# A change to a kernel

A Trainium2 kernel in Tile for eight cores. Each change is traced through the code before it is run; then its result is given, and at the end why.

## The inputs

From the reference program:

~~~python
kernel_name = 'mk_vit_tower_postln_d1_tok_img768_r4_d61e68'
~~~

The reference program's inputs, by name, type and shape, before any split over the cores:

~~~text
x: bfloat16 [64, 224, 224, 3]
L0_tok_W: bfloat16 [192, 768]
L0_tok_b: bfloat16 [192]
L0_tok_cls_token: bfloat16 [1, 1, 192]
L0_tok_pos_embed: bfloat16 [1, 197, 192]
L0_attn_w_in: bfloat16 [768, 192]
L0_attn_w_conv: bfloat16 [384, 1, 4]
L0_attn_w_xproj: bfloat16 [33, 384]
L0_attn_w_dt: bfloat16 [384, 1]
L0_attn_b_dt: bfloat16 [384]
L0_attn_a_log: bfloat16 [384, 16]
L0_attn_d_param: bfloat16 [384]
L0_attn_w_out: bfloat16 [192, 384]
L0_ffn_W_qkv: bfloat16 [576, 192]
L0_ffn_b_qkv: bfloat16 [576]
L0_ffn_W_gate: bfloat16 [8, 192]
L0_ffn_b_gate: bfloat16 [8]
L0_ffn_A: bfloat16 [8, 16, 192]
L0_ffn_B_lora: bfloat16 [8, 576, 16]
L0_ffn_W_proj: bfloat16 [192, 192]
L0_ffn_b_proj: bfloat16 [192]
~~~

## The kernel

This version passes the check below. Parts that the changes do not touch are left out, as marked.

~~~python
from concourse import mybir
BF = mybir.dt.bfloat16
F32 = mybir.dt.float32
F16 = mybir.dt.float16
F32R = mybir.dt.float32r
AL = mybir.AluOpType
AF = mybir.ActivationFunctionType
AX = mybir.AxisListType
NIMG = 8
T = 197
TP = 198
KA, KB = 116, 82
SHIFT = 24.0
QS = (0, 98)
KW = (98, 99)
def input_shard_spec():
    return {"x": (("core_a", "core_b", "hbm"), None, None, None)}
def kernel(tc, ins, outs):
    nc = tc.nc
    out = outs[0]
    mm, tr = nc.tensor.matmul, nc.tensor.transpose
    V, S, G = nc.vector, nc.scalar, nc.gpsimd
    from contextlib import ExitStack
    with ExitStack() as st:
        cp = st.enter_context(tc.sbuf_pool(name="cp", bufs=1))
        wk = st.enter_context(tc.sbuf_pool(name="wk", bufs=2))
        w4 = st.enter_context(tc.sbuf_pool(name="w4", bufs=4))
        pu = st.enter_context(tc.psum_pool(name="pu", bufs=2))
        py = st.enter_context(tc.psum_pool(name="py", bufs=1))
# ... lines 30 to 32 left out
        def psf(p, n):
            t = pm.tile([128, 512], F32, name="mm", tag="mm")
            return t[:p, :n]
        def psb(p, n):
            t = pm.tile([128, 1024], BF, name="mb", tag="mm")
            return t[:p, :n]
        def psh(p, n):
            t = pm.tile([128, 1024], F16, name="mh", tag="mm")
            return t[:p, :n]
        x = ins["x"]
        xts = {}
        def load_x(b):
            for h in range(2):
                t = wk.tile([98, 768], BF, name="xt", tag="xt", bufs=4)
                src = x[b, h * 112:(h + 1) * 112, :, :].rearrange("(i r) (j w) c -> i j r (w c)", r=16, w=16)
                for i in range(7):
                    nc.sync.dma_start(out=t[i * 14:(i + 1) * 14, :].rearrange("p (r q) -> p r q", r=16), in_=src[i])
                xts[b, h] = t
        wtok = ld.tile([96, 2, 768], BF, name="wtok")
        nc.sync.dma_start(out=wtok[:], in_=ins["L0_tok_W"].rearrange("(m p) k -> p m k", p=96))
        load_x(0)
        pos = ld.tile([99, 2, 192], BF, name="pos")
        for h in range(2):
            nc.gpsimd.dma_start(out=pos[:, h, :], in_=ins["L0_tok_pos_embed"][0, QS[h]:QS[h] + 99, :])
        tokb = ld.tile([96, 2], BF, name="tokb")
        nc.gpsimd.dma_start(out=tokb[:], in_=ins["L0_tok_b"].rearrange("(m p) -> p m", p=96))
        clsT = ld.tile([96, 2], BF, name="clsT")
        nc.gpsimd.dma_start(out=clsT[:], in_=ins["L0_tok_cls_token"][0, 0, :].rearrange("(m p) -> p m", p=96))
        win = ld.tile([128, 6, 192], BF, name="win")
        nc.sync.dma_start(out=win[:], in_=ins["L0_attn_w_in"].rearrange("(j p) k -> p j k", p=128))
        wcv = ld.tile([128, 3, 4], BF, name="wcv")
        nc.sync.dma_start(out=wcv[:], in_=ins["L0_attn_w_conv"].rearrange("(j p) o k -> p j (o k)", p=128))
        wxp = ld.tile([33, 384], BF, name="wxp")
        nc.sync.dma_start(out=wxp[:], in_=ins["L0_attn_w_xproj"][:, :])
        wdtb = ld.tile([128, 3], BF, name="wdtb")
        nc.sync.dma_start(out=wdtb[:], in_=ins["L0_attn_w_dt"].rearrange("(j p) o -> p (j o)", p=128))
        bdt = cp.tile([128, 3], BF, name="bdt")
        nc.sync.dma_start(out=bdt[:], in_=ins["L0_attn_b_dt"].rearrange("(j p) -> p j", p=128))
        alog = ld.tile([128, 3, 16], BF, name="alog")
        nc.sync.dma_start(out=alog[:], in_=ins["L0_attn_a_log"].rearrange("(j p) n -> p j n", p=128))
        dpar = ld.tile([128, 3], BF, name="dpar")
        nc.sync.dma_start(out=dpar[:], in_=ins["L0_attn_d_param"].rearrange("(j p) -> p j", p=128))
        load_x(1)
        wout = ld.tile([96, 2, 384], BF, name="wout")
        nc.sync.dma_start(out=wout[:], in_=ins["L0_attn_w_out"].rearrange("(m p) k -> p m k", p=96))
        wqkv = ld.tile([96, 6, 192], BF, name="wqkv")
        nc.sync.dma_start(out=wqkv[:], in_=ins["L0_ffn_W_qkv"].rearrange("(m p) k -> p m k", p=96))
        wg = ld.tile([8, 192], BF, name="wg")
        nc.sync.dma_start(out=wg[:], in_=ins["L0_ffn_W_gate"][:, :])
        la = ld.tile([128, 192], BF, name="la")
        nc.sync.dma_start(out=la[:], in_=ins["L0_ffn_A"].rearrange("n r d -> (n r) d"))
        lb = ld.tile([96, 6, 8, 16], BF, name="lb")
        for j in range(6):
            nc.sync.dma_start(out=lb[:, j], in_=ins["L0_ffn_B_lora"][:, j * 96:(j + 1) * 96, :].rearrange("n p r -> p n r"))
        wpj = ld.tile([96, 2, 192], BF, name="wpj")
        nc.sync.dma_start(out=wpj[:], in_=ins["L0_ffn_W_proj"].rearrange("(m p) k -> p m k", p=96))
        ones = ld.tile([128, 128], BF, name="ones")
        V.memset(ones[:], 1.0)
        ident = cp.tile([128, 128], BF, name="ident")
        G.affine_select(out=ident[:], in_=ones[:], pattern=[[-1, 128]], compare_op=AL.is_equal, fill=0.0, base=0, channel_multiplier=1)
        identf = cp.tile([128, 128], F32, name="identf")
        V.tensor_copy(identf[:], ident[:])
        identh = cp.tile([128, 128], F16, name="identh")
        V.tensor_copy(identh[:], ident[:])
        identr = cp.tile([128, 128], F32R, name="identr")
        V.tensor_copy(identr[:], ident[:])
        identc = cp.tile([128, 96], BF, name="identc")
        V.memset(identc[96:128], 0.0)
        V.tensor_copy(identc[:96], ident[:96, :96])
        mhalf = cp.tile([128, 2], F32, name="mhalf")
        V.memset(mhalf[:], -0.5)
        sht = cp.tile([128, 1], F32, name="sht")
        V.memset(sht[:], -SHIFT)
        wtr = ld.tile([96, 2, 768], BF, name="wtr")
# ... lines 107 to 109 left out
        wtT = cp.tile([128, 6, 192], BF, name="wtT")
# ... lines 111 to 117 left out
        posT = cp.tile([96, 2, T], F32, name="posT")
        ps = psb(96, 400).rearrange("p (m t) -> p m t", m=2)
# ... lines 120 to 122 left out
        tokbf = cp.tile([96, 2], F32, name="tokbf")
# ... lines 124 to 127 left out
        wcvf = ld.tile([128, 3, 4], F32, name="wcvf")
        V.tensor_copy(wcvf[:], wcv[:])
        dgC = cp.tile([128, 3, 4, 128], F32R, name="dgC")
# ... lines 131 to 133 left out
        wiT = cp.tile([128, 2, 768], BF, name="wiT")
# ... lines 135 to 141 left out
        wdt = cp.tile([128, 3], F32, name="wdt")
        V.tensor_copy(wdt[:], wdtb[:])
        onesh = cp.tile([33, 128], F16, name="onesh")
        V.memset(onesh[:], 1.0)
        wxf = cp.tile([128, 3, 80], F32R, name="wxf")
        V.tensor_scalar(wxf[:], ones[:, 0:80].unsqueeze(1).to_broadcast([128, 3, 80]), 0.0, None, op0=AL.mult)
        ps = psb(128, 108).rearrange("p (j k) -> p j k", j=3)
# ... lines 149 to 153 left out
        amat = cp.tile([128, 3, 16], F32, name="amat")
        S.activation(amat[:], alog[:], AF.Exp)
        V.tensor_scalar(amat[:], amat[:], -1.0, None, op0=AL.mult)
        dparf = cp.tile([128, 3], F32, name="dparf")
        V.tensor_copy(dparf[:], dpar[:])
        dgD = cp.tile([128, 3, 128], F32R, name="dgD")
        for j in range(3):
            V.tensor_scalar(dgD[:, j, :], ident[:], dparf[:, j:j + 1], None, op0=AL.mult)
        xT = [cp.tile([128, 6, 2, T], BF, name=f"xT{p}") for p in range(1)]
        ab = [cp.tile([128, 2, 4, TP], F32, name=f"ab{p}") for p in range(3)]
        h1T = [cp.tile([128, 2, T], F16, name=f"h1T{p}") for p in range(3)]
# ... lines 165 to 171 left out
        hhs = [cp.tile([128, 2, 2, TP], BF, name=f"hh{p}") for p in range(3)]
        hls = [cp.tile([128, 2, 2, TP], BF, name=f"hl{p}") for p in range(3)]
# ... lines 174 to 176 left out
        x0r = [cp.tile([128, 2, 4 + TP], F32R, name=f"x0r{p}") for p in range(2)]
        for t in x0r:
            V.tensor_scalar(t[:, :, 0:4], ones[:, 0:8].rearrange("p (a b) -> p a b", a=2), 0.0, None, op0=AL.mult)
        Mp = [[cp.tile([128, 16, k], F16, name=f"M{p}{k}") for k in (KA, KB)] for p in range(4)]
        dTp = [cp.tile([128, 4, 384], F16, name=f"dT{p}") for p in range(2)]
# ... lines 182 to 186 left out
        W = {}
        def late_setup():
            woT = cp.tile([128, 3, 192], F32R, name="woT")
# ... lines 190 to 196 left out
            wq = cp.tile([128, 2, 2, 12, 32], BF, name="wq")
            wv = cp.tile([128, 2, 12, 17], BF, name="wv")
# ... lines 199 to 201 left out
            blq = cp.tile([128, 2, 12, 32], BF, name="blq")
            blv = cp.tile([128, 12, 17], BF, name="blv")
# ... lines 204 to 228 left out
            wga = cp.tile([128, 2, 136], BF, name="wga")
# ... lines 230 to 232 left out
            for m in range(2):
                tr(ps[:, m, 0:8], wg[:, m * 96:(m + 1) * 96], ident[:8, :8])
                tr(ps[:, m, 8:136], la[:, m * 96:(m + 1) * 96], ident[:])
            S.copy(wga[:96], ps)
            yield
            wpT = cp.tile([96, 2, 192], BF, name="wpT")
            ps = psb(96, 384).rearrange("p (m k) -> p m k", m=2)
            for m in range(2):
                for j in range(2):
                    tr(ps[:, m, j * 96:(j + 1) * 96], wpj[:, j, m * 96:(m + 1) * 96], ident[:96, :96])
            S.copy(wpT[:], ps)
            rI = cp.tile([128, 192], BF, name="rI")
            G.memset(rI[96:128], 0.0)
            G.memset(rI[:96, 0:96], 0.0)
            G.tensor_copy(rI[:96, 96:192], ident[:96, :96])
            nc.sync.dma_start(out=rI[96:97, :], in_=ins["L0_ffn_b_proj"].rearrange("(o n) -> o n", o=1))
            W.update(wq=wq, wv=wv, blq=blq, blv=blv, wga=wga, wpT=wpT, rI=rI)
            yield
        def fl(ap):
            return ap.rearrange("p b t -> p (b t)")
        def front(p, r):
            halves = [(bb, h) for bb in range(2) for h in range(2)]
            pend = None
            for bb, h in halves:
                xt = xts[2 * p + bb, h]
                if pend is not None:
                    pend()
                ps = psb(128, 588).rearrange("p (k t) -> p k t", k=6)
                for k in range(6):
                    tr(ps[:, k, :], xt[:, k * 128:(k + 1) * 128], ident[:98, :98])
                dst = xT[0][:, :, bb, 1 + h * 98:1 + h * 98 + 98]
                pend = (lambda d=dst, q=ps: S.copy(d, q))
                yield
            pend()
            if p < 3:
                load_x(2 * p + 2)
                load_x(2 * p + 3)
            yield
            hh, hl = hhs[p % 3], hls[p % 3]
            r.update(hh=hh, hl=hl)
            def embed(m):
                ps = psf(96, 394)
                for k in range(6):
                    mm(ps, wtT[:, k, m * 96:(m + 1) * 96], xT[0][:, k].rearrange("p b t -> p (b t)"), start=(k == 0), stop=(k == 5))
                return ps
            def hadd(m, ps):
                hf = wk.tile([96, 2, T], F32, name="hf", tag="th", bufs=2)
                V.tensor_tensor(hf[:], ps.rearrange("p (b t) -> p b t", b=2), posT[:, m:m + 1, :].to_broadcast([96, 2, T]), op=AL.add)
                return hf
            def hsplit(m, hf):
                S.copy(hh[:96, m, :, 0:T], hf[:])
                G.tensor_tensor(hl[:96, m, :, 0:T], hf[:], hh[:96, m, :, 0:T], op=AL.subtract)
            e0 = embed(0)
            yield
            f0 = hadd(0, e0)
            e1 = embed(1)
            yield
            hsplit(0, f0)
            f1 = hadd(1, e1)
            yield
            hsplit(1, f1)
            yield
            yield from mamba_in(p, r)
        def inproj(r, c):
            ps = psf(128, 2 * TP)
            i = 0
            for m in range(2):
                for t in (r["hh"], r["hl"]):
                    mm(ps, wiT[:, m, c * 128:(c + 1) * 128], fl(t[:, m]), start=(i == 0), stop=(i == 3))
                    i += 1
            return ps
        def silu(dst, ps):
            th = wk.tile([128, 2 * TP], F32, name="th", tag="th", bufs=2)
            S.activation(th[:], ps, AF.Tanh)
            V.scalar_tensor_tensor(dst, th[:], 1.0, ps, op0=AL.add, op1=AL.mult)
        def zgate(r):
            r["zs"] = [None] * 3
            for j in range(3):
                ps = inproj(r, 3 + j)
                yield
                zs = wk.tile([128, 2, TP], F32, name="zs", tag="zs", bufs=3)
                silu(fl(zs[:]), ps)
                r["zs"][j] = zs
                yield
        def mamba_in(p, r):
            xs = [wk.tile([128, 2, TP], F32R, name="xs", tag="xs", bufs=5) for _ in range(3)]
            x0 = [None] * 3
            def split(j, ps):
                x0[j] = x0r[j % 2]
                S.copy(x0[j][:, :, 4:], ps.rearrange("p (b t) -> p b t", b=2))
            def conv(j):
                ps = psf(128, 2 * TP)
                for k in range(4):
                    mm(ps, dgC[:, j, k, :], x0[j][:, :, 1 + k:1 + k + TP], start=(k == 0), stop=(k == 3))
                return ps
            i0 = inproj(r, 0)
            yield
            split(0, i0)
            i1 = inproj(r, 1)
            yield
            split(1, i1)
            c0 = conv(0)
            yield
            silu(fl(xs[0][:]), c0)
            i2 = inproj(r, 2)
            yield
            split(2, i2)
            c1 = conv(1)
            yield
            silu(fl(xs[1][:]), c1)
            c2 = conv(2)
            yield
            silu(fl(xs[2][:]), c2)
            yield
            ps = psf(80, 2 * TP)
            for j in range(3):
                mm(ps, wxf[:, j, :], fl(xs[j][:]), start=(j == 0), stop=(j == 2))
            yield
            pj = wk.tile([80, 2, TP], F16, name="pj", tag="pj")
            S.copy(fl(pj[:]), ps)
            scr = nc.dram_tensor(f"cscr{p}", [2, 16, TP], F16)
            nc.sync.dma_start(out=scr[:, :, :].rearrange("b n t -> n b t"), in_=pj[64:80])
            cbcs = []
            for bb in range(2):
                cbc = wk.tile([128, 16, TP], F16, name="cbc", tag="cbc", bufs=4)
                nc.sync.dma_start(out=cbc[:].rearrange("p n t -> p (n t)"),
                                  in_=scr[bb:bb + 1].rearrange("o n t -> o (n t)").to_broadcast([128, 16 * TP]))
                cbcs.append(cbc)
            yield
            bps = psh(KA, 64).rearrange("p (i b n) -> p i b n", n=16, b=2)
            bT = wk.tile([KA, 2, 2, 16], F16, name="bT", tag="bT")
            for bb in range(2):
                tr(bps[:, 0, bb, :], pj[0:16, bb, 0:KA], identh[:16, :16])
                tr(bps[:KB, 1, bb, :], pj[0:16, bb, KA:TP], identh[:16, :16])
            yield
            V.tensor_copy(bT[:, 0], bps[:, 0])
            V.tensor_copy(bT[:KB, 1], bps[:KB, 1])
            dt = [wk.tile([128, 2, TP], F32, name="dt", tag="dt", bufs=4) for _ in range(3)]
            dtx = wk.tile([128, 3, 2, TP], F16, name="dtx", tag="dtx", bufs=1)
            ps = psf(128, 2 * TP)
            mm(ps, onesh[32:33, :], fl(pj[32:33]), start=True, stop=True)
            yield
            for j in range(3):
                S.activation(fl(dt[j][:]), ps, AF.Softplus, scale=wdt[:, j:j + 1], bias=bdt[:, j:j + 1])
            yield
            Ms = []
            def mk(bb, i):
                if i == 0:
                    Ms.append([])
                k = (KA, KB)[i]
                Mt = Mp[(2 * p + bb) % 4][i]
                G.affine_select(out=Mt[:k], in_=bT[:k, i, bb].unsqueeze(2).to_broadcast([k, 16, k]),
                                pattern=[[0, 16], [-1, k]], compare_op=AL.is_equal, fill=0.0, base=0, channel_multiplier=1)
                Ms[bb].append(Mt)
            V.tensor_tensor(fl(dtx[:, 0]), fl(dt[0][:]), fl(xs[0][:]), op=AL.mult)
            mk(0, 0)
            yield
            V.tensor_tensor(fl(dtx[:, 1]), fl(dt[1][:]), fl(xs[1][:]), op=AL.mult)
            V.tensor_tensor(fl(dtx[:, 2]), fl(dt[2][:]), fl(xs[2][:]), op=AL.mult)
            yield
            dT = dTp[p % 2]
            pend = None
            for bb in range(2):
                for i, (o, k) in enumerate(((0, KA), (KA, KB))):
                    if pend:
                        pend()
                    ps = psh(k, 384)
                    for j in range(3):
                        tr(ps[:, j * 128:(j + 1) * 128], dtx[:, j, bb, o:o + k], identh[:])
                    pend = (lambda d=dT[:k, 2 * bb + i, :], q=ps: S.copy(d, q))
                    if (bb, i) != (0, 0):
                        mk(bb, i)
                    yield
            pend()
            r.update(xs=xs, cbc=cbcs, M=Ms, dt=dt, dT=dT)
            yield
        def dec(g):
            p, q = divmod(g, 24)
            j, q = divmod(q, 8)
            return p, j, q // 2, q % 2
        ub, hb, gb, yb = {}, {}, {}, {}
        def emit_exp(k, half):
            p, j, nq, _ = dec(2 * k)
            a = ab[k % 3]
            for n in (2 * half, 2 * half + 1):
                S.activation(a[:, :, n, 1:], res[p]["dt"][j][:, :, 1:], AF.Exp, scale=amat[:, j, 4 * nq + n:4 * nq + n + 1])
        def emit_u(g):
            p, j, nq, bb = dec(g)
            r = res[p]
            u = pu.tile([128, 1024], F32, name="u")
            MA, MB = r["M"][bb]
            la_ = r["dT"][:, bb * 2, j * 128:(j + 1) * 128]
            lb_ = r["dT"][:, bb * 2 + 1, j * 128:(j + 1) * 128]
            n0 = nq * 4
            uv = u[:, 0:4 * TP].rearrange("p (s t) -> p s t", t=TP)
            mm(uv[:, 0:3, 0:KA], la_, MA[:, n0:n0 + 3, :], start=True, stop=True)
            mm(uv[:, 3, 0:KA], la_, MA[:, n0 + 3, :], start=True, stop=True)
            mm(uv[:, 0:2, KA:], lb_, MB[:, n0:n0 + 2, :], start=True, stop=True)
            mm(uv[:, 2:4, KA:], lb_, MB[:, n0 + 2:n0 + 4, :], start=True, stop=True)
            ub[g] = u
        def emit_scan(g):
            p, j, nq, bb = dec(g)
            H = w4.tile([128, 4, TP], F32R, name="H", bufs=4)
            a = ab[(g // 2) % 3]
            V.tensor_tensor_scan(H[:].rearrange("p s t -> p (s t)"), a[:, bb].rearrange("p s t -> p (s t)"),
                                 ub.pop(g)[:, 0:4 * TP], 0.0, op0=AL.mult, op1=AL.add)
            hb[g] = H
        def emit_mult(g):
            p, j, nq, bb = dec(g)
            H = hb[g]
            G.tensor_tensor(H[:], H[:], res[p]["cbc"][bb][:, 4 * nq:4 * nq + 4, :], op=AL.mult)
        def emit_y(g):
            p, j, nq, bb = dec(g)
            H = hb.pop(g)
            if nq == 0 and bb == 0:
                yps = py.tile([128, 512], F32, name="yps")
                mm(yps[:, :2 * TP], dgD[:, j, :], fl(res[p]["xs"][j][:]), start=True, stop=False)
                yb[0] = yps
            yps = yb[0]
            for s in range(4):
                mm(yps[:, bb * TP:(bb + 1) * TP], identr[:], H[:, s, :], start=False, stop=(nq == 3 and s == 3 and bb == 1))
        def emit_yz(g):
            p, j, nq, bb = dec(g)
            if nq == 3 and bb == 1:
                if j == 0:
                    res[p]["yz"] = wk.tile([128, 3, 2, TP], F32R, name="yz", tag="yz", bufs=1)
                V.tensor_tensor(fl(res[p]["yz"][:, j]), yb[0][:, :2 * TP], fl(res[p]["zs"][j][:]), op=AL.mult)
        def lnorm(ps, dst, box):
            hs = at.tile([99, 2, 192], F32, name="hs", tag="hs")
            dst = hs if dst is None else dst
            box.append(hs)
            S.copy(hs[:], ps)
            stt = w4.tile([99, 2, 6], F32, name="stt")
            mv = w4.tile([99, 2, 2], F32, name="mv")
            rs = w4.tile([99, 2], F32, name="rs")
            for h in range(2):
                V.bn_stats(stt[:, h, :], hs[:, h, :])
                V.bn_aggr(mv[:, h, :], stt[:, h, :])
            yield
            G.tensor_scalar(rs[:], mv[:, :, 1], 1e-5, None, op0=AL.add)
            G.tensor_tensor(rs[:], rs[:], mhalf[:99], op=AL.pow)
            yield
            for h in range(2):
                V.tensor_scalar(dst[:, h, :], hs[:, h, :], mv[:, h, 0:1], rs[:, h:h + 1], op0=AL.subtract, op1=AL.mult)
            yield
        def transp(src, dt_, idn):
            t = pm.tile([128, 512 if dt_ == F32 else 1024], dt_, name="mt", tag="mm")
            ps = t[:96, :400].rearrange("p (m t) -> p m t", m=2)
            for m in range(2):
                for h in range(2):
                    tr(ps[:, m, QS[h]:QS[h] + KW[h]], src[:KW[h], h, m * 96:(m + 1) * 96], idn[:KW[h], :KW[h]])
            return ps[:, :, :T]
        lock = [False]
        def attn(p, bb):
            r = res[p]
            b = 2 * p + bb
            for _ in range(3 * bb):
                yield
            yz = r["yz"]
            mine = at.tile([99, 2, 192], BF, name="mine", tag="mine")
            ps = psf(99, 384).rearrange("p (h e) -> p h e", h=2)
            for h in range(2):
                for j in range(3):
                    mm(ps[:, h, :], yz[:, j, bb, QS[h]:QS[h] + 99], W["woT"][:, j, :], start=(j == 0), stop=False)
                for m in range(2):
                    for i, t in enumerate((r["hh"], r["hl"])):
                        mm(ps[:, h, m * 96:(m + 1) * 96], t[:, m, bb, QS[h]:QS[h] + 99], ident[:, :96], start=False, stop=(m == 1 and i == 1))
            yield
            box = []
            yield from lnorm(ps, None, box)
            h1 = box[0]
            hT1 = h1T[b % 3]
            ps = transp(h1, F32, identf)
            yield
            S.copy(hT1[:96], ps)
            hL = at.tile([96, 2, T], F16, name="hL", tag="hL")
            V.tensor_tensor(hL[:], ps, hT1[:96], op=AL.subtract)
            yield
            ps = psf(99, 272).rearrange("p (h e) -> p h e", h=2)
            for h in range(2):
                for m in range(2):
                    kk = 96 + m
                    mm(ps[:, h, :], hT1[:, m, QS[h]:QS[h] + 99], W["wga"][:, m, :], start=(m == 0), stop=False)
                for m in range(2):
                    mm(ps[:, h, 0:8], hL[:, m, QS[h]:QS[h] + 99], W["wga"][:96, m, 0:8], start=False, stop=(m == 1))
            yield
            gl = at.tile([99, 2, 136], F32, name="gl", tag="gl")
            S.copy(gl[:], ps)
            mx = w4.tile([99, 2, 8], F32, name="mx")
            for h in range(2):
                V.max(mx[:, h, :], gl[:, h, 0:8])
            ex = w4.tile([99, 2, 8], F32, name="ex")
            V.tensor_tensor(ex[:], gl[:, :, 0:8], mx[:, :, 0:1].to_broadcast([99, 2, 8]), op=AL.subtract)
            yield
            S.activation(ex[:], ex[:], AF.Exp)
            sm = w4.tile([99, 2, 1], F32, name="sm")
            V.reduce_sum(sm[:], ex[:], axis=AX.X)
            V.reciprocal(sm[:], sm[:])
            mk = w4.tile([99, 2, 8], F32, name="mk")
            V.tensor_tensor(mk[:], gl[:, :, 0:8], mx[:, :, 1:2].to_broadcast([99, 2, 8]), op=AL.is_ge)
            V.tensor_tensor(mk[:], mk[:], ex[:], op=AL.mult)
            V.tensor_tensor(mk[:], mk[:], sm[:].to_broadcast([99, 2, 8]), op=AL.mult)
            ad = at.tile([99, 2, 128], F16, name="ad", tag="ad")
            for h in range(2):
                V.tensor_tensor(ad[:, h].rearrange("p (n r) -> p n r", r=16), gl[:, h, 8:136].rearrange("p (n r) -> p n r", r=16),
                                mk[:, h, :].unsqueeze(2).to_broadcast([99, 8, 16]), op=AL.mult)
            yield
            ps = psh(128, 200)
            for h in range(2):
                tr(ps[:, QS[h]:QS[h] + KW[h]], ad[:KW[h], h, :], identh[:KW[h], :KW[h]])
            yield
            adT = at.tile([128, T], F16, name="adT", tag="adT")
            S.copy(adT[:], ps[:, :T])
            yield
            ps = psf(99, 408).rearrange("p (h e) -> p h e", h=2)
            for h in range(2):
                for m in range(2):
                    kk = 96 + m
                    mm(ps[:, h, :], hT1[:, m, QS[h]:QS[h] + 99], W["wv"][:, m].rearrange("p h c -> p (h c)"), start=(m == 0), stop=False)
                mm(ps[:, h, :], adT[:, QS[h]:QS[h] + 99], W["blv"][:].rearrange("p h c -> p (h c)"), start=False, stop=True)
            yield
            v = at.tile([99, 2, 12, 17], F16, name="v", tag="v")
            S.copy(v[:].rearrange("p h a c -> p h (a c)"), ps)
            qk = at.tile([128, 3, 2, T], F16, name="qk", tag="qk")
            on = at.tile([99, 2, 12, 16], F16, name="on", tag="on")
            def qkp(g):
                ps = psf(128, 394).rearrange("p (i t) -> p i t", i=2)
                for i in range(2):
                    for m in range(2):
                        kk = 96 + m
                        mm(ps[:, i, :], W["wq"][:, m, i, 4 * g:4 * g + 4].rearrange("p h c -> p (h c)"), hT1[:, m, :], start=(m == 0), stop=False)
                    mm(ps[:, i, :], W["blq"][:, i, 4 * g:4 * g + 4].rearrange("p h c -> p (h c)"), adT[:], start=False, stop=True)
                return ps
            def score(hd):
                g, jj = hd // 4, hd % 4
                ps = psf(99, 394).rearrange("p (k t) -> p k t", k=2)
                for kh in range(2):
                    mm(ps[:, kh, :], qk[32 * jj:32 * jj + 32, g, 1, QS[kh]:QS[kh] + 99], qk[32 * jj:32 * jj + 32, g, 0, :], start=True, stop=True)
                return ps
            def pv(g, P):
                O = pm.tile([128, 512], F32, name="O", tag="mm")
                Ov = O[:99, :136].rearrange("p (h a c) -> p h a c", h=2, c=17)
                for jj in range(4):
                    for qh in range(2):
                        for kh in range(2):
                            mm(Ov[:, qh, jj, :], P[:KW[kh], jj, kh, QS[qh]:QS[qh] + 99], v[:KW[kh], kh, 4 * g + jj, :], start=(kh == 0), stop=(kh == 1))
                return Ov
            def norm(g, Ov):
                rl = w4.tile([99, 2, 4, 1], F32, name="rl")
                V.reciprocal(rl[:], Ov[:, :, :, 16:17])
                V.tensor_tensor(on[:, :, 4 * g:4 * g + 4, :], Ov[:, :, :, 0:16], rl[:].to_broadcast([99, 2, 4, 16]), op=AL.mult)
            q0 = qkp(0)
            yield
            S.copy(qk[:, 0], q0)
            q1 = qkp(1)
            yield
            S.copy(qk[:, 1], q1)
            q2 = qkp(2)
            yield
            S.copy(qk[:, 2], q2)
            sc = score(0)
            yield
            Ps, O = [None] * 3, None
            for hd in range(12):
                g, jj = divmod(hd, 4)
                if jj == 0:
                    Ps[g] = w4.tile([99, 4, 2, T], BF, name="P", bufs=3)
                S.activation(Ps[g][:, jj], sc, AF.Exp, bias=sht[:99], scale=0.25)
                if jj == 3:
                    yield
                    O = pv(g, Ps[g])
                    yield
                    norm(g, O)
                if hd < 11:
                    sc = score(hd + 1)
                yield
            ps = transp(on[:].rearrange("p h a c -> p h (a c)"), F16, identh)
            yield
            oT = at.tile([96, 2, T], F16, name="oT", tag="oT")
            S.copy(oT[:], ps)
            yield
            ps = psf(99, 384).rearrange("p (h e) -> p h e", h=2)
            for h in range(2):
                mm(ps[:, h, :], hT1[:, 1, QS[h]:QS[h] + 99], W["rI"][:], start=True, stop=False)
                for m in range(2):
                    mm(ps[:, h, :], oT[:, m, QS[h]:QS[h] + 99], W["wpT"][:, m, :], start=False, stop=False)
                mm(ps[:, h, 0:96], hT1[:, 0, QS[h]:QS[h] + 99], identc[:], start=False, stop=True)
            yield
            yield from lnorm(ps, mine, [])
            while lock[0]:
                yield
            lock[0] = True
            every = at.tile([99, 8, 384], BF, name="every", tag="every", bufs=1)
# ... lines 626 to 636 left out
        def zfront(p):
            yield from zgate(res[p])
            if p < 3:
                yield from front(p + 1, res[p + 1])
        class Bg:
            def __init__(self, gen, rate):
                self.gen, self.rate, self.acc, self.done = gen, rate, 0.0, False
            def hop(self):
                if not self.done:
                    try:
                        next(self.gen)
                    except StopIteration:
                        self.done = True
                return not self.done
        def drain(bs):
            while any([b.hop() for b in bs]):
                pass
        res = [dict() for _ in range(4)]
        ET = mybir.EngineType
        with tc.manual_schedule(engines={ET.PE, ET.Activation, ET.DVE, ET.Pool}):
            drain([Bg(front(0, res[0]), 1)])
            bg = []
            fronts = None
            setup = Bg(late_setup(), 0.5)
            N = 96
            for half in range(2):
                emit_exp(0, half)
            emit_u(0)
            attns = []
            for i in range(N + 4):
                p, q = divmod(i, 24)
                if i < N and q == 0:
                    drain([b for b in bg if b is fronts])
                    if p == 1:
                        drain([setup])
                        ld_cm.__exit__(None, None, None)
                        at = st.enter_context(tc.sbuf_pool(name="at", bufs=2, reuse_waits="tile"))
                    bg = [b for b in bg if not b.done]
                    if p == 0:
                        bg.append(setup)
                    fronts = Bg(zfront(p), 1.6)
                    bg.append(fronts)
                if q == 4 and p > 0 and i < N:
                    drain(attns)
                    attns = [Bg(attn(p - 1, bb), 1.85 + 0.1 * bb) for bb in range(2)]
                    bg += attns
                if i + 1 < N:
                    if q == 23:
                        drain([fronts])
                    emit_u(i + 1)
                if 0 <= i - 1 < N:
                    emit_mult(i - 1)
                if 0 <= i - 4 < N:
                    emit_yz(i - 4)
                for b in bg:
                    b.acc += b.rate
                    if b.acc >= 1:
                        b.acc -= 1
                        b.hop()
                if i < N:
                    emit_scan(i)
                    k = i // 2 + 1
                    if 2 * k < N:
                        if k % 12 == 0:
                            drain([fronts])
                        emit_exp(k, i % 2)
                if 0 <= i - 3 < N:
                    emit_y(i - 3)
                for b in bg:
                    if b.acc >= 1:
                        b.acc -= 1
                        b.hop()
            drain(attns)
            drain([Bg(attn(3, bb), 1) for bb in range(2)])
~~~

## The check

Each version is built for the chip and then run in the instruction-level simulator with its race detector on. The run must end, and the outputs must be finite and agree with the reference within bounds. A version can fail by a data race, a semaphore race, a deadlock, NaN or inf, wrong values, a read of memory that it has not written, or a refusal by the build. The simulator fills memory that was never written with NaN and refuses most reads of bytes that still belong to an earlier tile. Tile gives a tile its slot at its first write; tiles of one tag take their slots in the order in which the code first writes them, while other ready work may be reordered; a deadlock over slots is found when the kernel is built. The race detector takes semaphore waits and drains, with what follows from them, as order. Queue order serves between TensorE's matmuls and transposes, except in the row-tile case below; on another engine it does not order a compute instruction's write after an earlier compute instruction's read, whatever the distance. It also counts as data races, when nothing orders them, two engines on one PSUM bank and 32-partition quadrant, reads included; two matmuls from different row tiles of one tiling mode into one bank and quadrant; and two Pool instructions in which different Q7 cores both read or both write the same 16 partitions, the cores being counted from each operand's start partition. A wait on an engine's compute instruction covers its earlier compute instructions. Most reads of SBUF or PSUM bytes last written under another tensor's name are refused, padding included.

## Change 1, to the kernel above

~~~diff
--- before.py
+++ after.py
@@ -251,53 +251,38 @@
         def fl(ap):
             return ap.rearrange("p b t -> p (b t)")
         def front(p, r):
-            halves = [(bb, h) for bb in range(2) for h in range(2)]
-            pend = None
-            for bb, h in halves:
-                xt = xts[2 * p + bb, h]
-                if pend is not None:
-                    pend()
-                ps = psb(128, 588).rearrange("p (k t) -> p k t", k=6)
-                for k in range(6):
-                    tr(ps[:, k, :], xt[:, k * 128:(k + 1) * 128], ident[:98, :98])
-                dst = xT[0][:, :, bb, 1 + h * 98:1 + h * 98 + 98]
-                pend = (lambda d=dst, q=ps: S.copy(d, q))
+            for bb in range(2):
+                for h in range(2):
+                    xt = xts[2 * p + bb, h]
+                    ps = psb(128, 588).rearrange("p (k t) -> p k t", k=6)
+                    for k in range(6):
+                        tr(ps[:, k, :], xt[:, k * 128:(k + 1) * 128], ident[:98, :98])
+                    S.copy(xT[0][:, :, bb, 1 + h * 98:1 + h * 98 + 98], ps)
                 yield
-            pend()
             if p < 3:
                 load_x(2 * p + 2)
                 load_x(2 * p + 3)
-            yield
             hh, hl = hhs[p % 3], hls[p % 3]
             r.update(hh=hh, hl=hl)
-            def embed(m):
+            hf = []
+            for m in range(2):
                 ps = psf(96, 394)
                 for k in range(6):
                     mm(ps, wtT[:, k, m * 96:(m + 1) * 96], xT[0][:, k].rearrange("p b t -> p (b t)"), start=(k == 0), stop=(k == 5))
-                return ps
-            def hadd(m, ps):
-                hf = wk.tile([96, 2, T], F32, name="hf", tag="th", bufs=2)
-                V.tensor_tensor(hf[:], ps.rearrange("p (b t) -> p b t", b=2), posT[:, m:m + 1, :].to_broadcast([96, 2, T]), op=AL.add)
-                return hf
-            def hsplit(m, hf):
-                S.copy(hh[:96, m, :, 0:T], hf[:])
-                G.tensor_tensor(hl[:96, m, :, 0:T], hf[:], hh[:96, m, :, 0:T], op=AL.subtract)
-            e0 = embed(0)
-            yield
-            f0 = hadd(0, e0)
-            e1 = embed(1)
-            yield
-            hsplit(0, f0)
-            f1 = hadd(1, e1)
-            yield
-            hsplit(1, f1)
+                f = wk.tile([96, 2, T], F32, name="hf", tag="th", bufs=2)
+                V.tensor_tensor(f[:], ps.rearrange("p (b t) -> p b t", b=2), posT[:, m:m + 1, :].to_broadcast([96, 2, T]), op=AL.add)
+                hf.append(f)
+            yield
+            for m in range(2):
+                S.copy(hh[:96, m, :, 0:T], hf[m][:])
+                G.tensor_tensor(hl[:96, m, :, 0:T], hf[m][:], hh[:96, m, :, 0:T], op=AL.subtract)
             yield
             yield from mamba_in(p, r)
         def inproj(r, c):
             ps = psf(128, 2 * TP)
             i = 0
-            for m in range(2):
-                for t in (r["hh"], r["hl"]):
+            for t in (r["hh"], r["hl"]):
+                for m in range(2):
                     mm(ps, wiT[:, m, c * 128:(c + 1) * 128], fl(t[:, m]), start=(i == 0), stop=(i == 3))
                     i += 1
             return ps
@@ -309,45 +294,32 @@
             r["zs"] = [None] * 3
             for j in range(3):
                 ps = inproj(r, 3 + j)
-                yield
                 zs = wk.tile([128, 2, TP], F32, name="zs", tag="zs", bufs=3)
                 silu(fl(zs[:]), ps)
                 r["zs"][j] = zs
                 yield
         def mamba_in(p, r):
             xs = [wk.tile([128, 2, TP], F32R, name="xs", tag="xs", bufs=5) for _ in range(3)]
-            x0 = [None] * 3
-            def split(j, ps):
-                x0[j] = x0r[j % 2]
-                S.copy(x0[j][:, :, 4:], ps.rearrange("p (b t) -> p b t", b=2))
+            def xin(j):
+                S.copy(x0r[j % 2][:, :, 4:], inproj(r, j).rearrange("p (b t) -> p b t", b=2))
             def conv(j):
                 ps = psf(128, 2 * TP)
                 for k in range(4):
-                    mm(ps, dgC[:, j, k, :], x0[j][:, :, 1 + k:1 + k + TP], start=(k == 0), stop=(k == 3))
-                return ps
-            i0 = inproj(r, 0)
-            yield
-            split(0, i0)
-            i1 = inproj(r, 1)
-            yield
-            split(1, i1)
-            c0 = conv(0)
-            yield
-            silu(fl(xs[0][:]), c0)
-            i2 = inproj(r, 2)
-            yield
-            split(2, i2)
-            c1 = conv(1)
-            yield
-            silu(fl(xs[1][:]), c1)
-            c2 = conv(2)
-            yield
-            silu(fl(xs[2][:]), c2)
+                    mm(ps, dgC[:, j, k, :], x0r[j % 2][:, :, 1 + k:1 + k + TP], start=(k == 0), stop=(k == 3))
+                silu(fl(xs[j][:]), ps)
+            xin(0)
+            yield
+            conv(0)
+            xin(1)
+            yield
+            conv(1)
+            xin(2)
+            yield
+            conv(2)
             yield
             ps = psf(80, 2 * TP)
             for j in range(3):
                 mm(ps, wxf[:, j, :], fl(xs[j][:]), start=(j == 0), stop=(j == 2))
-            yield
             pj = wk.tile([80, 2, TP], F16, name="pj", tag="pj")
             S.copy(fl(pj[:]), ps)
             scr = nc.dram_tensor(f"cscr{p}", [2, 16, TP], F16)
@@ -364,14 +336,12 @@
             for bb in range(2):
                 tr(bps[:, 0, bb, :], pj[0:16, bb, 0:KA], identh[:16, :16])
                 tr(bps[:KB, 1, bb, :], pj[0:16, bb, KA:TP], identh[:16, :16])
-            yield
             V.tensor_copy(bT[:, 0], bps[:, 0])
             V.tensor_copy(bT[:KB, 1], bps[:KB, 1])
             dt = [wk.tile([128, 2, TP], F32, name="dt", tag="dt", bufs=4) for _ in range(3)]
             dtx = wk.tile([128, 3, 2, TP], F16, name="dtx", tag="dtx", bufs=1)
             ps = psf(128, 2 * TP)
             mm(ps, onesh[32:33, :], fl(pj[32:33]), start=True, stop=True)
-            yield
             for j in range(3):
                 S.activation(fl(dt[j][:]), ps, AF.Softplus, scale=wdt[:, j:j + 1], bias=bdt[:, j:j + 1])
             yield
@@ -384,26 +354,21 @@
                 G.affine_select(out=Mt[:k], in_=bT[:k, i, bb].unsqueeze(2).to_broadcast([k, 16, k]),
                                 pattern=[[0, 16], [-1, k]], compare_op=AL.is_equal, fill=0.0, base=0, channel_multiplier=1)
                 Ms[bb].append(Mt)
-            V.tensor_tensor(fl(dtx[:, 0]), fl(dt[0][:]), fl(xs[0][:]), op=AL.mult)
             mk(0, 0)
-            yield
-            V.tensor_tensor(fl(dtx[:, 1]), fl(dt[1][:]), fl(xs[1][:]), op=AL.mult)
-            V.tensor_tensor(fl(dtx[:, 2]), fl(dt[2][:]), fl(xs[2][:]), op=AL.mult)
+            for j in range(3):
+                V.tensor_tensor(fl(dtx[:, j]), fl(dt[j][:]), fl(xs[j][:]), op=AL.mult)
             yield
             dT = dTp[p % 2]
-            pend = None
             for bb in range(2):
                 for i, (o, k) in enumerate(((0, KA), (KA, KB))):
-                    if pend:
-                        pend()
+                    if (bb, i) != (0, 0):
+                        mk(bb, i)
                     ps = psh(k, 384)
                     for j in range(3):
                         tr(ps[:, j * 128:(j + 1) * 128], dtx[:, j, bb, o:o + k], identh[:])
-                    pend = (lambda d=dT[:k, 2 * bb + i, :], q=ps: S.copy(d, q))
-                    if (bb, i) != (0, 0):
-                        mk(bb, i)
-                    yield
-            pend()
+                    S.copy(dT[:k, 2 * bb + i, :], ps)
+                    if i == 0 or bb == 0:
+                        yield
             r.update(xs=xs, cbc=cbcs, M=Ms, dt=dt, dT=dT)
             yield
         def dec(g):
@@ -467,11 +432,11 @@
             rs = w4.tile([99, 2], F32, name="rs")
             for h in range(2):
                 V.bn_stats(stt[:, h, :], hs[:, h, :])
+            for h in range(2):
                 V.bn_aggr(mv[:, h, :], stt[:, h, :])
             yield
             G.tensor_scalar(rs[:], mv[:, :, 1], 1e-5, None, op0=AL.add)
             G.tensor_tensor(rs[:], rs[:], mhalf[:99], op=AL.pow)
-            yield
             for h in range(2):
                 V.tensor_scalar(dst[:, h, :], hs[:, h, :], mv[:, h, 0:1], rs[:, h:h + 1], op0=AL.subtract, op1=AL.mult)
             yield
@@ -486,8 +451,6 @@
         def attn(p, bb):
             r = res[p]
             b = 2 * p + bb
-            for _ in range(3 * bb):
-                yield
             yz = r["yz"]
             mine = at.tile([99, 2, 192], BF, name="mine", tag="mine")
             ps = psf(99, 384).rearrange("p (h e) -> p h e", h=2)
@@ -497,13 +460,11 @@
                 for m in range(2):
                     for i, t in enumerate((r["hh"], r["hl"])):
                         mm(ps[:, h, m * 96:(m + 1) * 96], t[:, m, bb, QS[h]:QS[h] + 99], ident[:, :96], start=False, stop=(m == 1 and i == 1))
-            yield
             box = []
             yield from lnorm(ps, None, box)
             h1 = box[0]
             hT1 = h1T[b % 3]
             ps = transp(h1, F32, identf)
-            yield
             S.copy(hT1[:96], ps)
             hL = at.tile([96, 2, T], F16, name="hL", tag="hL")
             V.tensor_tensor(hL[:], ps, hT1[:96], op=AL.subtract)
@@ -511,11 +472,9 @@
             ps = psf(99, 272).rearrange("p (h e) -> p h e", h=2)
             for h in range(2):
                 for m in range(2):
-                    kk = 96 + m
                     mm(ps[:, h, :], hT1[:, m, QS[h]:QS[h] + 99], W["wga"][:, m, :], start=(m == 0), stop=False)
                 for m in range(2):
                     mm(ps[:, h, 0:8], hL[:, m, QS[h]:QS[h] + 99], W["wga"][:96, m, 0:8], start=False, stop=(m == 1))
-            yield
             gl = at.tile([99, 2, 136], F32, name="gl", tag="gl")
             S.copy(gl[:], ps)
             mx = w4.tile([99, 2, 8], F32, name="mx")
@@ -526,11 +485,11 @@
             yield
             S.activation(ex[:], ex[:], AF.Exp)
             sm = w4.tile([99, 2, 1], F32, name="sm")
-            V.reduce_sum(sm[:], ex[:], axis=AX.X)
-            V.reciprocal(sm[:], sm[:])
             mk = w4.tile([99, 2, 8], F32, name="mk")
             V.tensor_tensor(mk[:], gl[:, :, 0:8], mx[:, :, 1:2].to_broadcast([99, 2, 8]), op=AL.is_ge)
+            V.reduce_sum(sm[:], ex[:], axis=AX.X)
             V.tensor_tensor(mk[:], mk[:], ex[:], op=AL.mult)
+            V.reciprocal(sm[:], sm[:])
             V.tensor_tensor(mk[:], mk[:], sm[:].to_broadcast([99, 2, 8]), op=AL.mult)
             ad = at.tile([99, 2, 128], F16, name="ad", tag="ad")
             for h in range(2):
@@ -540,17 +499,14 @@
             ps = psh(128, 200)
             for h in range(2):
                 tr(ps[:, QS[h]:QS[h] + KW[h]], ad[:KW[h], h, :], identh[:KW[h], :KW[h]])
-            yield
             adT = at.tile([128, T], F16, name="adT", tag="adT")
             S.copy(adT[:], ps[:, :T])
             yield
             ps = psf(99, 408).rearrange("p (h e) -> p h e", h=2)
             for h in range(2):
                 for m in range(2):
-                    kk = 96 + m
                     mm(ps[:, h, :], hT1[:, m, QS[h]:QS[h] + 99], W["wv"][:, m].rearrange("p h c -> p (h c)"), start=(m == 0), stop=False)
                 mm(ps[:, h, :], adT[:, QS[h]:QS[h] + 99], W["blv"][:].rearrange("p h c -> p (h c)"), start=False, stop=True)
-            yield
             v = at.tile([99, 2, 12, 17], F16, name="v", tag="v")
             S.copy(v[:].rearrange("p h a c -> p h (a c)"), ps)
             qk = at.tile([128, 3, 2, T], F16, name="qk", tag="qk")
@@ -559,16 +515,15 @@
                 ps = psf(128, 394).rearrange("p (i t) -> p i t", i=2)
                 for i in range(2):
                     for m in range(2):
-                        kk = 96 + m
                         mm(ps[:, i, :], W["wq"][:, m, i, 4 * g:4 * g + 4].rearrange("p h c -> p (h c)"), hT1[:, m, :], start=(m == 0), stop=False)
                     mm(ps[:, i, :], W["blq"][:, i, 4 * g:4 * g + 4].rearrange("p h c -> p (h c)"), adT[:], start=False, stop=True)
-                return ps
-            def score(hd):
+                S.copy(qk[:, g], ps)
+            def score(hd, P):
                 g, jj = hd // 4, hd % 4
                 ps = psf(99, 394).rearrange("p (k t) -> p k t", k=2)
                 for kh in range(2):
                     mm(ps[:, kh, :], qk[32 * jj:32 * jj + 32, g, 1, QS[kh]:QS[kh] + 99], qk[32 * jj:32 * jj + 32, g, 0, :], start=True, stop=True)
-                return ps
+                S.activation(P[:, jj], ps, AF.Exp, bias=sht[:99], scale=0.25)
             def pv(g, P):
                 O = pm.tile([128, 512], F32, name="O", tag="mm")
                 Ov = O[:99, :136].rearrange("p (h a c) -> p h a c", h=2, c=17)
@@ -576,38 +531,36 @@
                     for qh in range(2):
                         for kh in range(2):
                             mm(Ov[:, qh, jj, :], P[:KW[kh], jj, kh, QS[qh]:QS[qh] + 99], v[:KW[kh], kh, 4 * g + jj, :], start=(kh == 0), stop=(kh == 1))
-                return Ov
-            def norm(g, Ov):
                 rl = w4.tile([99, 2, 4, 1], F32, name="rl")
                 V.reciprocal(rl[:], Ov[:, :, :, 16:17])
                 V.tensor_tensor(on[:, :, 4 * g:4 * g + 4, :], Ov[:, :, :, 0:16], rl[:].to_broadcast([99, 2, 4, 16]), op=AL.mult)
-            q0 = qkp(0)
-            yield
-            S.copy(qk[:, 0], q0)
-            q1 = qkp(1)
-            yield
-            S.copy(qk[:, 1], q1)
-            q2 = qkp(2)
-            yield
-            S.copy(qk[:, 2], q2)
-            sc = score(0)
-            yield
-            Ps, O = [None] * 3, None
-            for hd in range(12):
-                g, jj = divmod(hd, 4)
-                if jj == 0:
-                    Ps[g] = w4.tile([99, 4, 2, T], BF, name="P", bufs=3)
-                S.activation(Ps[g][:, jj], sc, AF.Exp, bias=sht[:99], scale=0.25)
-                if jj == 3:
+            yield
+            qkp(0)
+            yield
+            qkp(1)
+            yield
+            P = w4.tile([99, 4, 2, T], BF, name="P", bufs=3)
+            score(0, P)
+            score(1, P)
+            yield
+            qkp(2)
+            yield
+            score(2, P)
+            score(3, P)
+            yield
+            for g in range(3):
+                old = P
+                pv(g, old)
+                if g < 2:
+                    P = w4.tile([99, 4, 2, T], BF, name="P", bufs=3)
+                    score(4 * g + 4, P)
                     yield
-                    O = pv(g, Ps[g])
+                    score(4 * g + 5, P)
+                    score(4 * g + 6, P)
                     yield
-                    norm(g, O)
-                if hd < 11:
-                    sc = score(hd + 1)
+                    score(4 * g + 7, P)
                 yield
             ps = transp(on[:].rearrange("p h a c -> p h (a c)"), F16, identh)
-            yield
             oT = at.tile([96, 2, T], F16, name="oT", tag="oT")
             S.copy(oT[:], ps)
             yield
@@ -617,7 +570,6 @@
                 for m in range(2):
                     mm(ps[:, h, :], oT[:, m, QS[h]:QS[h] + 99], W["wpT"][:, m, :], start=False, stop=False)
                 mm(ps[:, h, 0:96], hT1[:, 0, QS[h]:QS[h] + 99], identc[:], start=False, stop=True)
-            yield
             yield from lnorm(ps, mine, [])
             while lock[0]:
                 yield
@@ -655,56 +607,48 @@
         ET = mybir.EngineType
         with tc.manual_schedule(engines={ET.PE, ET.Activation, ET.DVE, ET.Pool}):
             drain([Bg(front(0, res[0]), 1)])
-            bg = []
-            fronts = None
+            bg, fronts, attns = [], None, []
             setup = Bg(late_setup(), 0.5)
             N = 96
             for half in range(2):
                 emit_exp(0, half)
             emit_u(0)
-            attns = []
             for i in range(N + 4):
                 p, q = divmod(i, 24)
                 if i < N and q == 0:
-                    drain([b for b in bg if b is fronts])
                     if p == 1:
                         drain([setup])
                         ld_cm.__exit__(None, None, None)
                         at = st.enter_context(tc.sbuf_pool(name="at", bufs=2, reuse_waits="tile"))
                     bg = [b for b in bg if not b.done]
+                    fronts = Bg(zfront(p), 1)
+                    bg.append(fronts)
                     if p == 0:
                         bg.append(setup)
-                    fronts = Bg(zfront(p), 1.6)
-                    bg.append(fronts)
                 if q == 4 and p > 0 and i < N:
                     drain(attns)
-                    attns = [Bg(attn(p - 1, bb), 1.85 + 0.1 * bb) for bb in range(2)]
+                    attns = [Bg(attn(p - 1, bb), 1) for bb in range(2)]
                     bg += attns
                 if i + 1 < N:
-                    if q == 23:
+                    if q == 22:
                         drain([fronts])
                     emit_u(i + 1)
-                if 0 <= i - 1 < N:
-                    emit_mult(i - 1)
+                if i < N:
+                    k = i // 2 + 1
+                    if 2 * k < N:
+                        emit_exp(k, i % 2)
                 if 0 <= i - 4 < N:
                     emit_yz(i - 4)
+                if i < N:
+                    emit_scan(i)
                 for b in bg:
                     b.acc += b.rate
                     if b.acc >= 1:
                         b.acc -= 1
                         b.hop()
-                if i < N:
-                    emit_scan(i)
-                    k = i // 2 + 1
-                    if 2 * k < N:
-                        if k % 12 == 0:
-                            drain([fronts])
-                        emit_exp(k, i % 2)
+                if 0 <= i - 1 < N:
+                    emit_mult(i - 1)
                 if 0 <= i - 3 < N:
                     emit_y(i - 3)
-                for b in bg:
-                    if b.acc >= 1:
-                        b.acc -= 1
-                        b.hop()
             drain(attns)
             drain([Bg(attn(3, bb), 1) for bb in range(2)])
~~~

### Trace

1. The hunks in order, with what each touches.
   - `front`: transposes and `S.copy` now share a hop, both embeds are in one hop, and both splits are in one. It touches tag "mm", tag "th" (2 buffers), `xT[0]`, `hh` and `hl`.
   - `inproj`: the loop order over `t` and `m` is swapped. It touches PSUM tag "mm".
   - `zgate`: one yield per `j` instead of two. It touches tag "zs" (3 buffers) and "th".
   - `mamba_in`: fewer yields around `x0r`, `xs` (5), `pj`, `bT`, `dt` (4), `dtx` (1), `Mp` and `dTp`.
   - `lnorm` and `attn`: fewer yields, and statistics and gating order swapped. Score and exp are fused, and the "P" tiles (3) follow a new order.
   - Driver: rates become 1, the second hop loop goes, the drain moves to q == 22, and `emit_exp`, `emit_yz`, `emit_scan` and `emit_mult` are reordered.

2. `inproj` order. The four products are summed over the pairs (hh,0), (hh,1), (hl,0), (hl,1). `start=(i == 0)` and `stop=(i == 3)` still mark the first and last, all in one bank region. The same four terms are added, so this closes.

3. `front` and tag "th". Both `hf` tiles are live at once, with two slots. The `silu` tiles of `zgate` come earlier and their readers (`V.scalar_tensor_tensor`) are already emitted. The next "th" write is in `conv(0)`, after both `hsplit` reads. It closes. The region of `xT[0]` written is unchanged.

4. PSUM tag "mm". Is any tile now held across a hop? Each `psf`, `psb` or `psh` in the edited parts is evacuated in the hop that fills it, so fewer are held than before. The removed yields carry no waits of their own; Tile makes the semaphores. It closes.

5. `emit_exp` now precedes `emit_scan(i)`. At i, k = i//2+1 writes `ab[k%3]`, and scan i reads `ab[(i//2)%3]`. At i=4, k=3 writes `ab[0]` and scan 4 reads `ab[2]`; the last reader of `ab[0]` was scan 1. At i=94, 2k=96 fails the guard. It closes.

6. `res[p]["dt"]` at the period border. At i=22, k=12 needs `res[1]["dt"]`. `drain([fronts])` at q == 22 comes earlier in the same iteration, so `r.update(xs=xs, ... dt=dt, dT=dT)` has run. `emit_u(24)` comes at i=23. Both names exist, and it closes.

7. "H" (4), "u" (2) and "yps" (1). Scan i takes the slot of H(i-4), last read by `emit_y(i-4)` at iteration i-1. `emit_u(i+1)` takes the slot of u(i-1), scanned at i-1. At i=11 `emit_yz(7)` precedes `emit_y(8)`, which opens a new `yps`. All three close.

8. Tag "dt", 4 buffers. When does `fronts` write the next three? It now hops once per iteration, so hop n is at i = n-1 for p=0. Hops 1–3 are `zgate` j=0,1,2. Hops 4 and 5 are the two image transposes, and hop 6 the embeds. Hop 7 is the splits and hop 8 `xin(0)`. Hops 9 and 10 are `conv(0)`/`xin(1)` and `conv(1)`/`xin(2)`, and hop 11 is `conv(2)`. Hop 12 is `pj` and `cbc`. Hop 13 is `bps`, `bT` and the three `S.activation(fl(dt[j][:]), ps, AF.Softplus, ...)`. Hop 13 falls at i=12.

9. Slots at i=12. The initial `front(0)` filled three of four. dt(1,0) takes the fourth. dt(1,1) takes the slot of dt(0,0), whose exp readers are k=0..3, the last at i=5. dt(1,2) needs the slot of dt(0,1). Its readers are k=4..7, because `dec(2k)` gives j=1 for q=8..14. k=7 is emitted at i=12 (half 0) and at i=13 (half 1).

10. Is the reader at i=13 behind the writer on one queue? At i=12, `emit_exp(7, 0)` comes before the hop loop, and the hop emits the Softplus into dt(1,2). `emit_exp(7, 1)`, which reads `res[0]["dt"][1]`, is emitted one iteration later. Both are `S.activation`, and `tc.manual_schedule(engines={ET.PE, ET.Activation, ET.DVE, ET.Pool})` names Activation, so the written order is taken to hold there. The Trainium skill states that ScalarE's queue is strict FIFO (TensorE page). The Softplus waits for a slot whose release depends on an Exp queued behind it. That is a cycle.

11. Could the earlier code have had the same cycle? Its Softplus was hop 27 (6 zgate, 9 front, 11 mamba yields before it). At 1.6 hops per iteration, 27 hops need about i=16, after i=13. The difference comes from the change, which shortens the chain to 13 hops.

12. Tag "zs", 3 buffers, the same question. For p=1, hops at i=24, 25, 26 write zs j=0,1,2. The first two take slots whose readers were emitted at i=11 and i=19. The third needs the slot of zs(0,2), read by `emit_yz(23)` at i=27. The writer is `V.scalar_tensor_tensor` at i=26 and the reader `V.tensor_tensor` at i=27, both on DVE, so it is a second cycle. Formerly the third write was hop 6, at i=27 in the second hop loop, after `emit_yz(23)`.

13. Remaining places. "xs" (5): the new third tile at hop 11 needs xs(0,0), last read by `emit_y(0)` at i=3, so it closes. `yz` is read from q == 4, after `emit_yz` at q=3. "P" keeps three tiles, one per group, and every `pv` follows its four scores. Gating: `mk` by `is_ge` does not depend on `sm`, and the reciprocal precedes its use. The left-out parts of `late_setup` add nothing to tags "dt" or "zs" in the printed lines.

14. Weighing. The "dt" cycle at i=12 comes first and depends only on the written order; the "zs" cycle at i=26 has the same form. No value error was found ahead of them. The forecast is a slot deadlock found at build time. The remaining doubt is whether the manual schedule pins order as taken in step 10.

Verdict before the run: it deadlocks (chance of passing: 5 in 100).

### Result

The version deadlocked.

~~~text
concourse.bass_interp.DeadlockException: Deadlock detected!
Tile dt_973 (needed by I-979, InstActivation from kernel.py::346) is waiting for a slot of tag 'dt' (without tag= or offset=, a tile's tag is its name) of pool 'wk' (bufs=4); all of that tag's slots are held by dt_505, dt_506, dt_971, dt_972.
Tile xt_1364 (needed by I-1365, InstDMACopy from kernel.py::49) is waiting for a slot of tag 'xt' (without tag= or offset=, a tile's tag is its name) of pool 'wk' (bufs=4); all of that tag's slots are held by xt_708, xt_716, xt_724, xt_732.
If the tiles on a line above must be live at the same time, raise bufs= for their tag or give some of them another tag.
Core 0, ins I-990, InstActivation from kernel.py::383 deadlocked waiting for instruction I-979, InstActivation from kernel.py::346 to start in instruction I-990
Core 0, ins I-991, InstActivation from kernel.py::383 deadlocked waiting for instruction I-990, InstActivation from kernel.py::383 to start in instruction I-991
Core 0, ins I-997, InstTensorTensor from kernel.py::359 deadlocked waiting for instruction I-979, InstActivation from kernel.py::346 to complete in instruction I-997
Core 0, ins I-1008, InstActivation from kernel.py::383 deadlocked waiting for instruction I-991, InstActivation from kernel.py::383 to start in instruction I-1008
Core 0, ins I-1011, InstTensorScalarPtr from kernel.py::402 deadlocked waiting for instruction I-990, InstActivation from kernel.py::383 to complete in instruction I-1011
Core 0, ins I-1011, InstTensorScalarPtr from kernel.py::402 deadlocked waiting for instruction I-991, InstActivation from kernel.py::383 to complete in instruction I-1011
Core 0, ins I-1011, InstTensorScalarPtr from kernel.py::402 deadlocked waiting for instruction I-997, InstTensorTensor from kernel.py::359 to start in instruction I-1011
Core 0, ins I-1015, InstMatmult from kernel.py::368 deadlocked waiting for instruction I-997, InstTensorTensor from kernel.py::359 to complete in instruction I-1015
[cut]
~~~

## Trying a fix

Steps 9, 10 and 12 found this: dt_973, wanted by Softplus I-979, waits behind itself for an Exp (kernel.py::383); the "zs" cycle follows. Both writers come one hop early. A leading yield in `zfront` moves them to i=13 and i=27, behind `emit_exp(7, 1)` and `emit_yz(23)`, without more buffers.

~~~diff
--- before.py
+++ after.py
@@ -588,4 +588,5 @@
             yield
         def zfront(p):
+            yield
             yield from zgate(res[p])
             if p < 3:
~~~

In every period the Softplus hop now falls at q=13 and the third "zs" write at q=3, each after the last slot reader in the same iteration. The last front hop falls at q=18, before the drain at q=22, and no space is added. The margin is exactly one hop. Left-out lines, chiefly those using `every`, are the remaining risk; other printed tags close. Chance of passing: 87 in 100.

The patched version passed the check.

The run confirms that one leading `yield` lets the version pass; it was not run on a chip. It cures the fault for the check, giving up one iteration's earlier start of the `zfront` work. No run isolated the zs cycle. "In every period the Softplus hop now falls at q=13" is false: `if p < 3` leaves period 3 without one. In period 0 the third "zs" write takes a free slot, so it has no earlier reader to follow. The `every` lines were guessed at only as a risk.

## Why change 1 failed

The deciding rule comes from the check, the code and the message. Tiles of a tag are first written in code order, and `tc.manual_schedule` keeps Activation in written order. A first write on that queue therefore cannot wait for a slot whose last reader is written later on the same queue. Here the Softplus that needs the slot is written at i=12 and `emit_exp(7, 1)` at i=13.

Before the change, the longer chain at rate 1.6 wrote the Softplus at i=16, after the last Exp of j=1, and the second hop loop wrote the third zs tile after `emit_yz(23)`.

On a chip. The build stops while the instructions are being ordered, so no program exists and nothing reaches a chip.

The trace in hindsight. Steps 8 to 10 decided it, and they hold on recounting. So does step 11: 6+9+11 yields, hop 27, i=16 at rate 1.6. The result settles the doubt in steps 10 and 14: the written order is pinned on Activation. Step 12's zs cycle recounts, but the printed message does not show it: DVE is already stuck on instructions written at i=13 and i=14, so i=26 was not reached on that engine. The patched version does not have it, its third zs write being at i=27 after `emit_yz(23)`. Step 13's remark on `late_setup` was limited to the printed lines.

To carry over. When yields are merged or rates changed in a manually scheduled pipeline, recount the iteration of each new first write to a rotating tag. Compare it with the iteration that writes the last reader of the tile whose slot it reuses, above all when both sit on one engine. Where the two fall in the same iteration, compare their places within it.
